# A change to a kernel

A Trainium2 kernel in raw Bass for eight cores. Each change is traced through the code before it is run; then its result is given, and at the end why.

## The inputs

From the reference program:

~~~python
kernel_name = 'mk_prb_d1_jaxref_2048_5848e3'
def setup_inputs(seed: int = 0):
    np.random.seed(seed)
    _w = jnp.asarray
    def _L0_attn_setup():
        import jax, jax.numpy as jnp
        import numpy as np
        HIDDEN = 2048
        NUM_HEADS = 16
        HEAD_DIM = HIDDEN // NUM_HEADS
        SCALE = HEAD_DIM ** (-0.5)
        key = jax.random.key(seed)
        ks = jax.random.split(key, 5)
        B, S = (2, 2048)
        init = HIDDEN ** (-0.5)
        return {'hidden_states': jax.random.normal(ks[0], (B, S, HIDDEN), dtype=jnp.float32), 'Wq': jax.random.normal(ks[1], (HIDDEN, HIDDEN), dtype=jnp.float32) * init, 'Wk': jax.random.normal(ks[2], (HIDDEN, HIDDEN), dtype=jnp.float32) * init, 'Wv': jax.random.normal(ks[3], (HIDDEN, HIDDEN), dtype=jnp.float32) * init, 'Wo': jax.random.normal(ks[4], (HIDDEN, HIDDEN), dtype=jnp.float32) * init}
    _L0_attn_in = _L0_attn_setup()
    def _L0_ffn_setup():
        import jax, jax.numpy as jnp
        import numpy as np
        B_, S, D = (4, 4096, 2048)
        OUT = 2048
        E, R = (8, 16)
        ALPHA = 32.0
        SCALING = ALPHA / R
        key = jax.random.key(seed)
        ks = jax.random.split(key, 6)
        x = jax.random.normal(ks[0], (B_, S, D), dtype=jnp.float32)
        W_base = jax.random.normal(ks[1], (OUT, D), dtype=jnp.float32) * D ** (-0.5)
        b_base = jax.random.normal(ks[2], (OUT,), dtype=jnp.float32) * 0.01
        router_W = jax.random.normal(ks[3], (E, D), dtype=jnp.float32) * D ** (-0.5)
        A = jax.random.normal(ks[4], (E, R, D), dtype=jnp.float32) * D ** (-0.5)
        Bw = jax.random.normal(ks[5], (E, OUT, R), dtype=jnp.float32) * 0.02
        return {'x': x, 'W_base': W_base, 'b_base': b_base, 'router_W': router_W, 'A': A, 'Bw': Bw}
    _L0_ffn_in = _L0_ffn_setup()
    _d = {
        "L0_attn_hidden_states": _L0_attn_in["hidden_states"],
        "L0_attn_Wq": _L0_attn_in["Wq"],
        "L0_attn_Wk": _L0_attn_in["Wk"],
        "L0_attn_Wv": _L0_attn_in["Wv"],
        "L0_attn_Wo": _L0_attn_in["Wo"],
        "L0_ffn_W_base": _L0_ffn_in["W_base"],
        "L0_ffn_b_base": _L0_ffn_in["b_base"],
        "L0_ffn_router_W": _L0_ffn_in["router_W"],
        "L0_ffn_A": _L0_ffn_in["A"],
        "L0_ffn_Bw": _L0_ffn_in["Bw"],
    }
    _x0 = _d["L0_attn_hidden_states"]
    _d["L0_attn_hidden_states"] = jax.random.normal(jax.random.fold_in(jax.random.key(seed), 1), (4, 2048, 2048), dtype=_x0.dtype)
    del _x0
    return _d
~~~

## The kernel

This version passes the check below.

~~~python
import numpy as np
import ml_dtypes
import concourse.bass as bass
import concourse.mybir as mybir
from contextlib import ExitStack
from concourse.bass_utils import run_bass_kernel_spmd
F32 = mybir.dt.float32
BF16 = mybir.dt.bfloat16
AF = mybir.ActivationFunctionType
ALU = mybir.AluOpType
AX = mybir.AxisListType
D = 2048
S = 2048
SO = 1024
H = 16
E = 8
R = 16
NC_ = 16
TW = 256
NX = S // TW
XT = NC_ * TW
NT = S // 128
ER = E * R
AW = ER + E
WC = NC_ * 128
SCALE = 128.0 ** -0.5
SHIFT = -24.0
EPS = 1e-5
LAG = 3
NP = 5
BY_ROW = (5, 6, 7)
PRO = (("V", 0), ("V", 1), ("V", 2), ("V", 3), ("K", 0), ("Q", 0), ("V", 4), ("V", 5), ("V", 6), ("V", 7), ("K", 1),
       ("Q", 1), ("V", 8), ("V", 9), ("V", 10), ("V", 11), ("K", 2), ("V", 12), ("V", 13), ("V", 14), ("K", 3),
       ("V", 15))
def pro_evicted(m):
    n = sum(kind == "V" for kind, _ in PRO[:m + 1])
    return n, m + 1 - n
def slot_units(h):
    if h < 15:
        units = [("K", s, 16) for s in range(4)] + [("Q", s, 16) for s in range(2)]
        if h < 12:
            units += [("V", 4 * (h % 4) + i, 16) for i in range(4)]
        return units
    return [("A", t, 4) for t in range(8)] + [("B", 0, 16), ("T", 0, 2), ("B", 1, 16)]
def ticks_after(h, t):
    total = sum(u[2] for u in slot_units(h))
    steps = 15 if 12 <= h < 15 else 16
    return min(total, -(-total * (t + 1) // steps))
def units_ending(h, t):
    out, at = [], 0
    before = ticks_after(h, t - 1) if t > 0 else 0
    for i, u in enumerate(slot_units(h)):
        at += u[2]
        if before < at <= ticks_after(h, t):
            out.append(i)
    return out
UNITS_BEFORE = [sum(10 if k < 12 else 6 for k in range(h)) for h in range(16)]
def turn(h, t):
    return 16 * h + t + max(h - 1, 0) + (1 if h >= 1 and t >= 2 else 0)
def sum_turn(h):
    return 16 * (h + 1) + 2 + h if h < 15 else turn(15, 15) + 1
def build():
    nc = bass.Bass("TRN2", target_bir_lowering=False)
    x_d = nc.dram_tensor("x", [NX, 128, NC_, TW], F32, kind="ExternalInput").ap()
    wq_d = nc.dram_tensor("wq", [H, 128, WC], F32, kind="ExternalInput").ap()
    wk_d = nc.dram_tensor("wk", [H, 128, WC], F32, kind="ExternalInput").ap()
    wv_d = nc.dram_tensor("wv", [4, 4, 128, WC], F32, kind="ExternalInput").ap()
    wo_d = nc.dram_tensor("wo", [NC_, 128, WC], F32, kind="ExternalInput").ap()
    wb_d = nc.dram_tensor("wb", [NC_, 128, WC], F32, kind="ExternalInput").ap()
    aw_d = nc.dram_tensor("aw", [128, NC_ * AW], F32, kind="ExternalInput").ap()
    bw_d = nc.dram_tensor("bw", [ER, D], F32, kind="ExternalInput").ap()
    bb_d = nc.dram_tensor("bb", [128, NC_], F32, kind="ExternalInput").ap()
    eye_d = nc.dram_tensor("eye", [128, 128], BF16, kind="ExternalInput").ap()
    xt_d = nc.dram_tensor("xt", [len(BY_ROW), 128, 2, D], F32, kind="ExternalInput").ap()
    y_d = nc.dram_tensor("y", [D, SO], F32, kind="ExternalOutput").ap()
    with ExitStack() as top:
        EC = top.enter_context
        def sb(name, shape, dt):
            return EC(nc.sbuf_tensor(name, shape, dt))
        xn_s = sb("xn_s", [128, NX * XT], BF16)
        attn_s = sb("attn_s", [128, H * SO], BF16)
        v_s = sb("v_s", [128, 2 * NT * 512], BF16)
        w_s = sb("w_s", [128, 8 * WC], BF16)
        k_s = sb("k_s", [128, 2 * S], BF16)
        q_s = sb("q_s", [128, 2 * SO], BF16)
        p_s = sb("p_s", [128, NP * SO], BF16)
        sum_s = sb("sum_s", [128, 2 * SO], BF16)
        rec_s = sb("rec_s", [128, SO], F32)
        aw_s = sb("aw_s", [128, NC_ * AW], BF16)
        bw_s = sb("bw_s", [ER, D], BF16)
        hm_s = sb("hm_s", [128, SO], BF16)
        ht_s = sb("ht_s", [128, SO], BF16)
        eye_s = sb("eye_s", [128, 128], BF16)
        mean_s = sb("mean_s", [128, 128], BF16)
        ones_s = sb("ones_s", [128, 128], BF16)
        comb_s = sb("comb_s", [128, 128], BF16)
        r_s = sb("r_s", [128, NT], F32)
        warm_s = sb("warm_s", [128, 1], F32)
        bn_s = sb("bn_s", [128, 2 * 4 * 6], F32)
        mv_s = sb("mv_s", [128, 2 * 2 * len(BY_ROW)], F32)
        lt_s = sb("lt_s", [128, 2], F32)
        ac_s = sb("ac_s", [128, 3], F32)
        dm_s = sb("dm_s", [128, TW], BF16)
        dr_s = sb("dr_s", [128, TW], BF16)
        bb_s = sb("bb_s", [128, NC_], F32)
        mx_s = sb("mx_s", [128, 8], F32)
        mk_s = sb("mk_s", [128, 8 * E], F32)
        c_s = sb("c_s", [128, 3], F32)
        sq_s = attn_s[:, 0:2 * XT]
        scr = attn_s[:, 2 * XT:2 * XT + 16 * TW]
        mp_s = scr[:, 0:2 * TW]
        sp_s = scr[:, 2 * TW:4 * TW]
        ln_s = scr[:, 4 * TW:6 * TW].bitcast(F32)
        mb_s = scr[:, 6 * TW:8 * TW]
        rb_s = scr[:, 8 * TW:16 * TW]
        xt_s = (attn_s[:, 12 * 1024:16 * 1024], attn_s[:, XT:2 * XT])
        stg_s = v_s[:, 0:NT * 512].bitcast(F32)
        P0 = EC(nc.psum_tensor("P0", [128, 1024], F32))
        P1 = EC(nc.psum_tensor("P1", [128, 1024], F32))
        PAV = EC(nc.psum_tensor("PAV", [128, 1024], F32))
        PPJ = EC(nc.psum_tensor("PPJ", [128, 1024], F32))
        PS = (P0, P1)
        def bank(b):
            return (P0, P1, PAV, PPJ)[b // 2][:, (b % 2) * 512:(b % 2 + 1) * 512]
        def sem(name):
            return EC(nc.semaphore(name))
        d_x = [sem(f"d_x{i}") for i in range(2 * NX)]
        d_xt = [sem(f"d_xt{i}") for i in range(len(BY_ROW))]
        d_x2 = [sem(f"d_x2{i}") for i in range(4)]
        d_w0 = [sem(f"d_w0{i}") for i in range(2)]
        d_wv = [sem(f"d_wv{i}") for i in range(4)]
        d_wk = [sem(f"d_wk{i}") for i in range(2)]
        d_wq = [sem(f"d_wq{i}") for i in range(2)]
        d_wo = [sem(f"d_wo{i}") for i in range(8)]
        d_xr = [sem(f"d_xr{i}") for i in range(4)]
        d_y = [sem(f"d_y{i}") for i in range(4)]
        d_aw, d_bw, d_bb, d_eye = (sem(n) for n in ("d_aw", "d_bw", "d_bb", "d_eye"))
        s_bn, s_mv, s_dm, s_dr, s_c2, a_lt, a_rt, a_ac, a_mv = (
            sem(n) for n in ("s_bn", "s_mv", "s_dm", "s_dr", "s_c2", "a_lt", "a_rt", "a_ac", "a_mv"))
        s_const, s_mp, s_mean, s_cen, s_sp, s_r, s_kq, s_xn, s_ev, s_rt, s_coll, s_norm, s_y = (
            sem(n) for n in ("s_const", "s_mp", "s_mean", "s_cen", "s_sp", "s_r", "s_kq", "s_xn", "s_ev", "s_rt",
                             "s_coll", "s_norm", "s_y"))
        a_warm, a_sq, a_ln, a_rstd, a_ev, a_turn, a_rec = (
            sem(n) for n in ("a_warm", "a_sq", "a_ln", "a_rstd", "a_ev", "a_turn", "a_rec"))
        t_m1, t_m2, t_s1, t_s2, t_r, t_pro, t_unit, t_sc, t_av, t_sum, t_base, t_y = (
            sem(n) for n in ("t_m1", "t_m2", "t_s1", "t_s2", "t_r", "t_pro", "t_unit", "t_sc", "t_av", "t_sum",
                             "t_base", "t_y"))
        xn4 = xn_s[:].rearrange("p (t c k) -> p t c k", c=NC_, k=TW)
        def xslice(c, s):
            return xn4[:, 2 * s:2 * s + 2, c, :]
        def xtok(c, t):
            o = (t // 2) * XT + c * TW + (t % 2) * 128
            return xn_s[:, o:o + 128]
        def two(ap):
            return ap.rearrange("p (a b) -> p a b", b=TW)
        def wslot(i):
            return w_s[:, i * WC:(i + 1) * WC]
        def wk(h, c):
            return wslot(4 + 2 * (h % 2))[:, c * 128:(c + 1) * 128]
        def wq(h, c):
            return wslot(5 + 2 * (h % 2))[:, c * 128:(c + 1) * 128]
        def wv(c):
            return w_s[:, c * 512:(c + 1) * 512]
        def kbuf(h):
            return k_s[:, (h % 2) * S:(h % 2 + 1) * S]
        def qbuf(h):
            return q_s[:, (h % 2) * SO:(h % 2 + 1) * SO]
        def vbuf(g, t):
            o = ((g % 2) * NT + t) * 512
            return v_s[:, o:o + 512]
        def pbuf(i):
            return p_s[:, (i % NP) * SO:(i % NP + 1) * SO]
        def sumbuf(h):
            return sum_s[:, (h % 2) * SO:(h % 2 + 1) * SO]
        def ybank(u):
            return bank(((6, 7), (0, 1), (2, 3), (4, 5))[u // 2 % 4][u % 2])
        def xres(u):
            return stg_s[:, (u % 4) * 512:(u % 4 + 1) * 512]
        def yout(u):
            return stg_s[:, (4 + u % 4) * 512:(5 + u % 4) * 512]
        block = EC(nc.Block())
        @block.sync
        def _(e):
            e.dma_start(out=eye_s[:], in_=eye_d).then_inc(d_eye, 16)
            e.dma_start(out=bb_s[:], in_=bb_d).then_inc(d_bb, 16)
            for u in range(32):
                j, s = u // 2, u % 2
                if u == 0:
                    e.wait_ge(t_av, 16 * 12)
                if u >= 4:
                    e.wait_ge(s_y, u - 3)
                e.dma_start(out=two(xres(u)), in_=x_d[2 * s:2 * s + 2, :, j, :].rearrange("t p k -> p t k")
                            ).then_inc(d_xr[u % 4], 16)
        @block.gpsimd
        def _(e):
            def load_x(i):
                for half in range(2):
                    o = i * XT + half * (XT // 2)
                    e.dma_start(out=xn_s[:, o:o + XT // 2].rearrange("p (c k) -> p c k", k=TW),
                                in_=x_d[i, :, half * 8:half * 8 + 8, :]).then_inc(d_x[2 * i + half], 16)
            def load_wv(g):
                for part in range(4):
                    e.dma_start(out=wslot(part), in_=wv_d[g, part]).then_inc(d_wv[part], 16)
            def load_wkq(h):
                e.dma_start(out=wslot(4 + 2 * (h % 2)), in_=wk_d[h]).then_inc(d_wk[h % 2], 16)
                e.dma_start(out=wslot(5 + 2 * (h % 2)), in_=wq_d[h]).then_inc(d_wq[h % 2], 16)
            def load_wo(n):
                src = (wb_d, wo_d)[n % 2][n // 2]
                e.dma_start(out=wslot(n % 8), in_=src).then_inc(d_wo[n % 8], 16)
            load_x(0)
            load_x(1)
            for k in range(2):
                e.dma_start(out=wslot(0)[:, k * 1024:(k + 1) * 1024], in_=wv_d[0, 0][:, k * 1024:(k + 1) * 1024]
                            ).then_inc(d_w0[k], 16)
            for part in range(1, 4):
                e.dma_start(out=wslot(part), in_=wv_d[0, part]).then_inc(d_wv[part], 16)
            load_wkq(0)
            for k in range(4):
                o = 2 * XT + k * (XT // 4)
                e.dma_start(out=xn_s[:, o:o + XT // 4].rearrange("p (c k) -> p c k", k=TW),
                            in_=x_d[2, :, 4 * k:4 * k + 4, :]).then_inc(d_x2[k], 16)
            load_x(3)
            load_x(4)
            for k, i in enumerate(BY_ROW):
                if k == 1:
                    e.wait_ge(t_s1, 4)
                if k == 2:
                    e.wait_ge(s_mv, 2)
                e.dma_start(out=xt_s[k % 2].rearrange("p (t w) -> p t w", w=D), in_=xt_d[k]).then_inc(d_xt[k], 16)
                load_x(i)
            load_wkq(1)
            e.dma_start(out=bw_s[:], in_=bw_d).then_inc(d_bw, 16)
            e.dma_start(out=aw_s[:], in_=aw_d).then_inc(d_aw, 16)
            e.wait_ge(t_pro, len(PRO))
            load_wv(1)
            for h in range(2, H):
                if h >= 3:
                    e.wait_ge(t_unit, UNITS_BEFORE[h - 3] + 6)
                if h == 15:
                    e.wait_ge(t_unit, UNITS_BEFORE[12])
                    for n in range(4):
                        load_wo(n)
                load_wkq(h)
                if h in (6, 10):
                    e.wait_ge(t_unit, UNITS_BEFORE[h - 2])
                    load_wv((h + 2) // 4)
            for n in range(4, 32):
                if n == 4:
                    e.wait_ge(t_unit, UNITS_BEFORE[14])
                if n == 6:
                    e.wait_ge(t_unit, UNITS_BEFORE[15])
                if n >= 8 and n % 2 == 0:
                    e.wait_ge(t_base, (n - 8) // 2 + 1)
                if n >= 8 and n % 2 == 1:
                    e.wait_ge(t_y, n - 7)
                load_wo(n)
        @block.vector
        def _(e):
            e.memset(mean_s[:], 1.0 / D)
            e.memset(ones_s[:], 1.0)
            e.memset(comb_s[:], 1.0 / 32)
            e.memset(c_s[:, 0:1], SHIFT)
            e.memset(c_s[:, 1:2], EPS)
            e.memset(c_s[:, 2:3], 0.0).then_inc(s_const, 1)
            def xchunks(i, half):
                o = i * XT + half * (XT // 2)
                return xn_s[:, o:o + XT // 2].rearrange("p (c k) -> p c k", k=TW)
            def rows(buf, i):
                return buf[:, i * TW:(i + 1) * TW].unsqueeze(1).to_broadcast([128, NC_ // 2, TW])
            def mean_parts(i):
                e.wait_ge(t_m1, i - 2)
                if i >= 4:
                    e.wait_ge(t_m2, i)
                e.tensor_copy(mp_s[:, 0:TW], bank(0)[:, 0:TW]).then_inc(s_mp, 1)
                e.wait_ge(s_mp, 2 * i - 5)
                e.tensor_sub(mp_s[:, TW:2 * TW], bank(0)[:, 0:TW], mp_s[:, 0:TW]).then_inc(s_mp, 1)
            def centre(i):
                e.wait_ge(t_m2, i + 1)
                if i >= 2:
                    e.wait_ge(s_cen, 2 * i - 2)
                e.tensor_copy(mb_s[:, (i % 2) * TW:(i % 2 + 1) * TW], bank(1)[:, 0:TW]).then_inc(s_mean, 1)
                e.wait_ge(s_mean, i + 1)
                if i == 2:
                    for k in range(4):
                        part = xn_s[:, 2 * XT + k * (XT // 4):2 * XT + (k + 1) * (XT // 4)].rearrange(
                            "p (c k) -> p c k", k=TW)
                        e.tensor_sub(part, part, mb_s[:, 0:TW].unsqueeze(1).to_broadcast([128, 4, TW])
                                     ).then_inc(s_cen if k % 2 else s_c2, 1)
                    return
                for half in range(2):
                    if i in BY_ROW:
                        e.wait_ge(d_x[2 * i + half], 16)
                    e.tensor_sub(xchunks(i, half), xchunks(i, half), rows(mb_s, i % 2)).then_inc(s_cen, 1)
            def square_parts(i):
                e.wait_ge(t_s1, i + 1)
                if i >= 1:
                    e.wait_ge(t_s2, i)
                e.tensor_copy(sp_s[:, 0:TW], bank(2)[:, 0:TW]).then_inc(s_sp, 1)
                e.wait_ge(s_sp, 2 * i + 1)
                e.tensor_sub(sp_s[:, TW:2 * TW], bank(2)[:, 0:TW], sp_s[:, 0:TW]).then_inc(s_sp, 1)
            def by_token(i):
                e.wait_ge(t_r, i + 1)
                e.tensor_copy(r_s[:, 2 * i:2 * i + 2], bank(3)[:, TW:TW + 2]).then_inc(s_r, 1)
            def row_moments(i, k):
                n = BY_ROW.index(i)
                if k == 0:
                    e.wait_ge(d_xt[n], 16)
                if n >= 1:
                    e.wait_ge(s_mv, 2 * n)
                for j in range(4):
                    e.bn_stats(out=bn_s[:, (4 * k + j) * 6:(4 * k + j + 1) * 6],
                               in_=xt_s[n % 2][:, k * D + j * 512:k * D + (j + 1) * 512]).then_inc(s_bn, 1)
                e.wait_ge(s_bn, 8 * n + 4 * k + 4)
                o = 2 * (2 * n + k)
                e.bn_aggr(out=mv_s[:, o:o + 2], in_=bn_s[:, 24 * k:24 * k + 24]).then_inc(s_mv, 1)
            def diagonals(i):
                n = BY_ROW.index(i)
                e.wait_ge(d_eye, 16)
                e.wait_ge(s_mv, 2 * n + 1 if i == 7 else 2 * n + 2)
                if i == 7:
                    e.wait_ge(a_mv, 1)
                if n >= 1:
                    e.wait_ge(t_s2, i)
                for k in range(2):
                    o = 2 * (2 * n + k)
                    e.tensor_scalar(dm_s[:, k * 128:(k + 1) * 128], eye_s[:], mv_s[:, o:o + 1], 1.0,
                                    ALU.mult, ALU.mult).then_inc(s_dm, 1)
                e.wait_ge(a_rt, n + 1)
                for k in range(2):
                    e.tensor_scalar(dr_s[:, k * 128:(k + 1) * 128], eye_s[:], r_s[:, 2 * i + k:2 * i + k + 1], 1.0,
                                    ALU.mult, ALU.mult).then_inc(s_dr, 1)
            def evict_kq(kind, s):
                m = PRO.index((kind, s))
                e.wait_ge(t_pro, m + 1)
                e.wait_ge(a_rstd, 2 * s + 2)
                dst = kbuf(0) if kind == "K" else qbuf(0)
                e.tensor_mul(dst[:, s * 512:(s + 1) * 512], bank(4 + m % 4), rb_s[:, s * 512:(s + 1) * 512]
                             ).then_inc(s_kq, 1)
            def scale(i):
                e.wait_ge(t_pro, (6, 6, 12, 12, 17, 17, 22, 22)[i])
                e.wait_ge(a_rstd, i + 1)
                if i not in BY_ROW:
                    e.wait_ge(a_sq, 2 * i + 2)
                e.wait_ge(s_cen, 2 * i + 2)
                for half in range(2):
                    e.tensor_mul(xchunks(i, half), xchunks(i, half), rows(rb_s, i)).then_inc(s_xn, 1)
            centre(0)
            centre(1)
            square_parts(0)
            square_parts(1)
            by_token(0)
            by_token(1)
            evict_kq("K", 0)
            evict_kq("Q", 0)
            centre(2)
            mean_parts(3)
            centre(3)
            square_parts(2)
            mean_parts(4)
            by_token(2)
            square_parts(3)
            centre(4)
            row_moments(5, 0)
            by_token(3)
            evict_kq("K", 1)
            square_parts(4)
            row_moments(5, 1)
            evict_kq("Q", 1)
            diagonals(5)
            centre(5)
            by_token(4)
            row_moments(6, 0)
            row_moments(6, 1)
            scale(0)
            diagonals(6)
            centre(6)
            evict_kq("K", 2)
            row_moments(7, 0)
            diagonals(7)
            centre(7)
            scale(1)
            evict_kq("K", 3)
            for i in range(2, NX):
                scale(i)
            def collapse(g):
                h, t = g // 16, g % 16
                e.wait_ge(a_turn, turn(h, t) + 1)
                if t == 0:
                    if h >= 2:
                        e.wait_ge(t_sum, h - 1)
                    e.tensor_copy(sumbuf(h), pbuf(g)).then_inc(s_coll, 1)
                else:
                    e.wait_ge(s_coll, g)
                    e.tensor_add(sumbuf(h), sumbuf(h), pbuf(g)).then_inc(s_coll, 1)
            def normalise(h):
                e.wait_ge(a_rec, h + 1)
                e.wait_ge(t_av, 16 * (h + 1))
                e.tensor_mul(attn_s[:, h * SO:(h + 1) * SO], PAV[:], rec_s[:]).then_inc(s_norm, 1)
            def evict(h, i):
                kind, idx, _ = slot_units(h)[i]
                n = UNITS_BEFORE[h] + (8 if kind == "T" else i)
                src = bank(7 if kind == "T" else 6 + n % 2)
                e.wait_ge(t_unit, n + 1)
                if kind == "K":
                    e.wait_ge(t_sc, 16 * h)
                    e.tensor_copy(kbuf(h + 1)[:, idx * 512:(idx + 1) * 512], src).then_inc(s_ev, 1)
                if kind == "Q":
                    e.wait_ge(t_sc, 16 * h)
                    e.tensor_copy(qbuf(h + 1)[:, idx * 512:(idx + 1) * 512], src).then_inc(s_ev, 1)
                if kind == "V":
                    g = h // 4 + 1
                    if g >= 2:
                        e.wait_ge(t_av, 64 * (g - 1))
                    e.tensor_copy(vbuf(g, idx), src).then_inc(s_ev, 1)
                if kind == "A":
                    mk = mk_s[:, idx * E:(idx + 1) * E]
                    e.reduce_max(mx_s[:, idx:idx + 1], src[:, ER:AW], axis=AX.X).then_inc(s_rt, 1)
                    e.wait_ge(s_rt, 2 * idx + 1)
                    e.tensor_scalar(mk, src[:, ER:AW], mx_s[:, idx:idx + 1], 2.0,
                                    ALU.is_equal, ALU.mult).then_inc(s_rt, 1)
                    e.wait_ge(s_rt, 2 * idx + 2)
                    e.tensor_mul(hm_s[:, idx * 128:(idx + 1) * 128].rearrange("p (a b) -> p a b", b=R),
                                 src[:, 0:ER].rearrange("p (a b) -> p a b", b=R),
                                 mk.unsqueeze(2).to_broadcast([128, E, R])).then_inc(s_ev, 1)
                if kind == "T":
                    e.tensor_copy(ht_s[:], src.bitcast(BF16)).then_inc(s_ev, 1)
            for h in range(H):
                for t in range(16):
                    if h + t > 0:
                        collapse(16 * h + t - 1)
                    for i in units_ending(h, t):
                        if slot_units(h)[i][0] != "B":
                            evict(h, i)
                    if h >= 1 and t == 2:
                        normalise(h - 1)
            collapse(255)
            normalise(15)
            e.wait_ge(d_bb, 16)
            for u in range(31):
                j = u // 2
                e.wait_ge(t_y, u + 1)
                e.wait_ge(d_xr[u % 4], 16 * (u // 4 + 1))
                if u >= 4:
                    e.wait_ge(d_y[u % 4], 16 * (u // 4))
                e.scalar_tensor_tensor(yout(u), ybank(u), bb_s[:, j:j + 1], xres(u),
                                       ALU.add, ALU.add).then_inc(s_y, 1)
            for half in range(2):
                part = slice(half * TW, (half + 1) * TW)
                e.wait_ge(t_y, 32 + half)
                if half == 0:
                    e.wait_ge(d_xr[3], 16 * 8)
                    e.wait_ge(d_y[3], 16 * 7)
                e.scalar_tensor_tensor(yout(31)[:, part], ybank(31 + half)[:, 0:TW], bb_s[:, 15:16],
                                       xres(31)[:, part], ALU.add, ALU.add).then_inc(s_y, 1)
        @block.scalar
        def _(e):
            e.wait_ge(s_const, 1)
            e.activation(warm_s[:], c_s[:, 2:3], AF.Exp, bias=c_s[:, 2:3]).then_inc(a_warm, 1)
            def square(i):
                for half in range(2):
                    e.wait_ge(s_cen, 2 * i + half + 1)
                    if i >= 2:
                        e.wait_ge(t_s1, i - 1)
                    o, q = i * XT + half * (XT // 2), (i % 2) * XT + half * (XT // 2)
                    e.activation(sq_s[:, q:q + XT // 2], xn_s[:, o:o + XT // 2], AF.Square,
                                 bias=c_s[:, 2:3]).then_inc(a_sq, 1)
            def rstd(i):
                e.wait_ge(t_s2, i + 1)
                if i >= 1:
                    e.wait_ge(a_rstd, i)
                e.activation(ln_s, bank(3)[:, 0:TW], AF.Ln, bias=c_s[:, 1:2]).then_inc(a_ln, 1)
                e.wait_ge(a_ln, i + 1)
                e.activation(rb_s[:, i * TW:(i + 1) * TW], ln_s, AF.Exp, bias=c_s[:, 2:3],
                             scale=-0.5).then_inc(a_rstd, 1)
            def last_row_moments():
                rows, o = xt_s[0][:, D:2 * D], 2 * (2 * 2 + 1)
                e.wait_ge(d_xt[2], 16)
                e.activation(rows, rows, AF.Copy, accum_out=ac_s[:, 0:1]).then_inc(a_ac, 1)
                e.wait_ge(a_ac, 1)
                e.activation(mv_s[:, o:o + 1], ac_s[:, 0:1], AF.Copy, scale=1.0 / D).then_inc(a_ac, 1)
                e.activation(ac_s[:, 1:2], ac_s[:, 0:1], AF.Copy, scale=-1.0 / D).then_inc(a_ac, 1)
                e.wait_ge(a_ac, 3)
                e.activation(rows, rows, AF.Square, bias=ac_s[:, 1:2], accum_out=ac_s[:, 2:3]).then_inc(a_ac, 1)
                e.wait_ge(a_ac, 4)
                e.activation(mv_s[:, o + 1:o + 2], ac_s[:, 2:3], AF.Copy, scale=1.0 / D).then_inc(a_mv, 1)
            def row_rstd(i):
                n = BY_ROW.index(i)
                e.wait_ge(s_mv, 2 * n + 1 if i == 7 else 2 * n + 2)
                if i == 7:
                    e.wait_ge(a_mv, 1)
                if n >= 1:
                    e.wait_ge(a_rt, n)
                e.activation(lt_s[:], mv_s[:, 4 * n:4 * n + 4].rearrange("p (k v) -> p k v", v=2)[:, :, 1], AF.Ln,
                             bias=c_s[:, 1:2]).then_inc(a_lt, 1)
                e.wait_ge(a_lt, n + 1)
                e.activation(r_s[:, 2 * i:2 * i + 2], lt_s[:], AF.Exp, bias=c_s[:, 2:3], scale=-0.5).then_inc(a_rt, 1)
            def spread_rstd(i):
                e.wait_ge(t_s2, i + 1)
                e.activation(rb_s[:, i * TW:(i + 1) * TW], bank(2)[:, 0:TW], AF.Copy).then_inc(a_rstd, 1)
            def evict_v(*tiles):
                for t in tiles:
                    m = PRO.index(("V", t))
                    e.wait_ge(t_pro, m + 1)
                    if t // 2 not in BY_ROW:
                        e.wait_ge(s_r, t // 2 + 1)
                    else:
                        e.wait_ge(a_rt, BY_ROW.index(t // 2) + 1)
                    e.activation(vbuf(0, t), bank(4 + m % 4), AF.Copy, scale=r_s[:, t:t + 1]).then_inc(a_ev, 1)
            square(0)
            square(1)
            rstd(0)
            rstd(1)
            evict_v(0, 1, 2, 3)
            square(2)
            square(3)
            rstd(2)
            evict_v(4, 5)
            rstd(3)
            square(4)
            evict_v(6, 7)
            row_rstd(5)
            rstd(4)
            spread_rstd(5)
            evict_v(8, 9, 10)
            row_rstd(6)
            evict_v(11)
            spread_rstd(6)
            last_row_moments()
            evict_v(12)
            row_rstd(7)
            spread_rstd(7)
            evict_v(13, 14, 15)
            def recip(h):
                e.wait_ge(t_sum, h + 1)
                if h >= 1:
                    e.wait_ge(s_norm, h)
                e.activation(rec_s[:], PS[sum_turn(h) % 2][:], AF.Ln, bias=c_s[:, 2:3]).then_inc(a_turn, 1)
                e.wait_ge(a_turn, sum_turn(h) + 1)
                e.activation(rec_s[:], rec_s[:], AF.Exp, bias=c_s[:, 2:3], scale=-1.0).then_inc(a_rec, 1)
            for h in range(H):
                for t in range(16):
                    g = 16 * h + t
                    e.wait_ge(t_sc, g + 1)
                    if g >= NP:
                        e.wait_ge(t_av, g - NP + 1)
                        e.wait_ge(s_coll, g - NP + 1)
                    e.activation(pbuf(g), PS[turn(h, t) % 2][:], AF.Exp, bias=c_s[:, 0:1],
                                 scale=SCALE).then_inc(a_turn, 1)
                    if h >= 1 and t == 1:
                        recip(h - 1)
            recip(15)
            for u in range(31):
                j, s = u // 2, u % 2
                e.wait_ge(s_y, u + 1)
                e.dma_start(out=y_d[j * 128:(j + 1) * 128, s * 512:(s + 1) * 512], in_=yout(u)
                            ).then_inc(d_y[u % 4], 16)
            for half in range(2):
                o = SO - 2 * TW + half * TW
                e.wait_ge(s_y, 32 + half)
                e.dma_start(out=y_d[15 * 128:16 * 128, o:o + TW], in_=yout(31)[:, half * TW:(half + 1) * TW]
                            ).then_inc(d_y[3], 16)
            for i in range(4):
                e.wait_ge(d_y[i], 16 * (9 if i == 3 else 8))
        @block.tensor
        def _(e):
            e.wait_ge(s_const, 1)
            def quarter(out, c):
                return out[32 * (c % 4):32 * (c % 4) + 32, 0:TW]
            def spin(n):
                for _ in range(n):
                    e.matmul(bank(7)[:, 0:128], lhsT=ones_s[:], rhs=ones_s[:], start=True, stop=True)
            def mean_whole(i):
                if i >= 1:
                    e.wait_ge(s_mean, i)
                for c in range(NC_):
                    if i == 1 and c == 8:
                        spin(20)
                    if i == 2 and c % 4 == 0:
                        e.wait_ge(d_x2[c // 4], 16)
                    if i < 2 and c % 8 == 0:
                        e.wait_ge(d_x[2 * i + c // 8], 16)
                    last = e.matmul(bank(1)[:, 0:TW], lhsT=mean_s[:], rhs=xn4[:, i, c, :],
                                    start=(c == 0), stop=(c == NC_ - 1))
                last.then_inc(t_m2, 1)
            def mean_parts(i):
                if i >= 4:
                    e.wait_ge(s_mp, 2)
                for c in range(NC_):
                    if c % 8 == 0:
                        e.wait_ge(d_x[2 * i + c // 8], 16)
                    last = e.matmul(quarter(bank(0), c), lhsT=mean_s[:, 0:32], rhs=xn4[:, i, c, :],
                                    start=(c < 4), stop=(c >= NC_ - 4), tile_position=(0, 32 * (c % 4)))
                last.then_inc(t_m1, 1)
            def mean(i):
                e.wait_ge(s_mean, i)
                for k in range(2):
                    e.wait_ge(s_mp, 2 * (i - 3) + k + 1)
                    last = e.matmul(bank(1)[:, 0:TW], lhsT=comb_s[:], rhs=mp_s[:, k * TW:(k + 1) * TW],
                                    start=(k == 0), stop=(k == 1))
                last.then_inc(t_m2, 1)
            def square_parts(i):
                if i >= 1:
                    e.wait_ge(s_sp, 2 * i)
                for c in range(NC_):
                    if c % 8 == 0:
                        e.wait_ge(a_sq, 2 * i + c // 8 + 1)
                    o = (i % 2) * XT + c * TW
                    last = e.matmul(quarter(bank(2), c), lhsT=mean_s[:, 0:32], rhs=sq_s[:, o:o + TW],
                                    start=(c < 4), stop=(c >= NC_ - 4), tile_position=(0, 32 * (c % 4)))
                last.then_inc(t_s1, 1)
            def variance(i):
                if i >= 1:
                    e.wait_ge(a_ln, i)
                    e.wait_ge(s_r, i)
                for k in range(2):
                    e.wait_ge(s_sp, 2 * i + k + 1)
                    last = e.matmul(bank(3)[:, 0:TW], lhsT=comb_s[:], rhs=sp_s[:, k * TW:(k + 1) * TW],
                                    start=(k == 0), stop=(k == 1))
                last.then_inc(t_s2, 1)
            def by_token(i):
                e.wait_ge(a_rstd, i + 1)
                for k in range(2):
                    o = i * TW + k * 128
                    last = e.matmul(bank(3)[:, TW + k:TW + k + 1], lhsT=rb_s[0:1, o:o + 128], rhs=ones_s[0:1, 0:1],
                                    start=True, stop=True)
                last.then_inc(t_r, 1)
            def spread(i):
                n = BY_ROW.index(i)
                e.wait_ge(s_mean, i)
                e.wait_ge(s_dm, 2 * n + 2)
                e.matmul(bank(1)[:, 0:TW], lhsT=ones_s[:], rhs=dm_s[:], start=True, stop=True).then_inc(t_m2, 1)
                if n == 0:
                    e.wait_ge(s_sp, 10)
                else:
                    e.wait_ge(a_rstd, i)
                e.wait_ge(s_dr, 2 * n + 2)
                e.matmul(bank(2)[:, 0:TW], lhsT=ones_s[:], rhs=dr_s[:], start=True, stop=True).then_inc(t_s2, 1)
            def pro_bank(m):
                if m >= 4:
                    v, kq = pro_evicted(m - 4)
                    if PRO[m - 4][0] == "V":
                        e.wait_ge(a_ev, v)
                    else:
                        e.wait_ge(s_kq, kq)
                return bank(4 + m % 4)
            def pro_v(t):
                out = pro_bank(PRO.index(("V", t)))
                for c in range(NC_):
                    if t in (4, 5) and c % 8 == 0:
                        e.wait_ge(s_c2, c // 8 + 1)
                    if t in (4, 5) and c % 8 == 4:
                        e.wait_ge(s_cen, 5 + c // 8)
                    if t not in (4, 5) and c % 8 == 0:
                        e.wait_ge(s_cen, 2 * (t // 2) + c // 8 + 1)
                    last = e.matmul(out, lhsT=xtok(c, t), rhs=wv(c), start=(c == 0), stop=(c == NC_ - 1))
                    if c == NC_ - 1:
                        last.then_inc(t_pro, 1)
                    if c == 7:
                        yield
            def pro_kq(kind, s):
                out = pro_bank(PRO.index((kind, s)))
                e.wait_ge(s_cen, 4 * s + 4)
                w = wk if kind == "K" else wq
                for c in range(NC_):
                    last = e.matmul(two(out), lhsT=w(0, c), rhs=xslice(c, s), start=(c == 0), stop=(c == NC_ - 1))
                    if c == NC_ - 1:
                        last.then_inc(t_pro, 1)
                    if c == 7:
                        yield
            def both(unit):
                for _ in unit:
                    pass
            mean_whole(0)
            mean_whole(1)
            outs = [pro_bank(t) for t in range(4)]
            for c in range(4):
                if c % 2 == 0:
                    e.wait_ge(d_w0[c // 2], 16)
                for t in range(2):
                    if c == 0:
                        e.wait_ge(s_cen, 1)
                    e.matmul(outs[t], lhsT=xtok(c, t), rhs=wv(c), start=(c == 0), stop=False)
            for part in range(4):
                if part >= 1:
                    e.wait_ge(d_wv[part], 16)
                for t in range(2 if part == 0 else 0, 4):
                    if part == 2 and t == 2:
                        by_token(0)
                    if part % 2 == 0:
                        e.wait_ge(s_cen, 2 * (t // 2) + part // 2 + 1)
                    for c in range(4 * part, 4 * part + 4):
                        last = e.matmul(outs[t], lhsT=xtok(c, t), rhs=wv(c), start=(c == 0), stop=(c == NC_ - 1))
                    if part == 3:
                        last.then_inc(t_pro, 1)
                if part == 0:
                    square_parts(0)
                if part == 1:
                    variance(0)
                    square_parts(1)
                if part == 2:
                    variance(1)
            e.wait_ge(d_wk[0], 16)
            both(pro_kq("K", 0))
            by_token(1)
            e.wait_ge(d_wq[0], 16)
            both(pro_kq("Q", 0))
            mean_whole(2)
            both(pro_v(4))
            mean_parts(3)
            unit = pro_v(5)
            next(unit)
            mean(3)
            both(unit)
            square_parts(2)
            unit = pro_v(6)
            next(unit)
            variance(2)
            both(unit)
            mean_parts(4)
            unit = pro_v(7)
            next(unit)
            by_token(2)
            square_parts(3)
            mean(4)
            both(unit)
            variance(3)
            both(pro_kq("K", 1))
            by_token(3)
            unit = pro_kq("Q", 1)
            next(unit)
            square_parts(4)
            both(unit)
            unit = pro_v(8)
            next(unit)
            variance(4)
            both(unit)
            spread(5)
            unit = pro_v(9)
            next(unit)
            by_token(4)
            both(unit)
            both(pro_v(10))
            both(pro_v(11))
            unit = pro_kq("K", 2)
            next(unit)
            spread(6)
            both(unit)
            both(pro_v(12))
            unit = pro_v(13)
            next(unit)
            spread(7)
            both(unit)
            both(pro_v(14))
            both(pro_kq("K", 3))
            both(pro_v(15))
            def base(j, s, out):
                n = 2 * j
                e.wait_ge(d_wo[n % 8], 16 * (n // 8 + 1))
                for c in range(NC_):
                    last = e.matmul(two(out), lhsT=wslot(n % 8)[:, c * 128:(c + 1) * 128], rhs=xslice(c, s),
                                    start=(c == 0), stop=False)
                    if c == NC_ - 1 and s == 1:
                        last.then_inc(t_base, 1)
                    yield
            def fill(h):
                for i, (kind, idx, _) in enumerate(slot_units(h)):
                    n = UNITS_BEFORE[h] + (8 if kind == "T" else i)
                    if kind == "B":
                        e.wait_ge(s_ev, UNITS_BEFORE[15] + 7 + 2 * idx)
                        yield from base(0, idx, ybank(idx))
                        continue
                    out = bank(7 if kind == "T" else 6 + n % 2)
                    if n < 2:
                        e.wait_ge(a_ev, pro_evicted(len(PRO) - 4 + n)[0])
                    else:
                        e.wait_ge(s_ev, n - 1)
                    if kind == "K":
                        if idx == 0:
                            e.wait_ge(d_wk[(h + 1) % 2], 16 * ((h + 1) // 2 + 1))
                        if h == 0:
                            e.wait_ge(s_xn, 4 * idx + 4)
                        for c in range(NC_):
                            last = e.matmul(two(out), lhsT=wk(h + 1, c), rhs=xslice(c, idx),
                                            start=(c == 0), stop=(c == NC_ - 1))
                            if c == NC_ - 1:
                                last.then_inc(t_unit, 1)
                            yield
                    if kind == "Q":
                        if idx == 0:
                            e.wait_ge(d_wq[(h + 1) % 2], 16 * ((h + 1) // 2 + 1))
                        for c in range(NC_):
                            last = e.matmul(two(out), lhsT=wq(h + 1, c), rhs=xslice(c, idx),
                                            start=(c == 0), stop=(c == NC_ - 1))
                            if c == NC_ - 1:
                                last.then_inc(t_unit, 1)
                            yield
                    if kind == "V":
                        if idx == 0:
                            for part in range(4):
                                e.wait_ge(d_wv[part], 16 * (h // 4 + (1 if part == 0 else 2)))
                        for c in range(NC_):
                            last = e.matmul(out, lhsT=xtok(c, idx), rhs=wv(c), start=(c == 0), stop=(c == NC_ - 1))
                            if c == NC_ - 1:
                                last.then_inc(t_unit, 1)
                            yield
                    if kind == "A":
                        if idx == 0:
                            e.wait_ge(d_aw, 16)
                        for c in range(NC_):
                            last = e.matmul(out[:, 0:AW], lhsT=xtok(c, idx), rhs=aw_s[:, c * AW:(c + 1) * AW],
                                            start=(c == 0), stop=(c == NC_ - 1))
                            if c == NC_ - 1:
                                last.then_inc(t_unit, 1)
                            if c % 4 == 3:
                                yield
                    if kind == "T":
                        e.wait_ge(d_eye, 16)
                        e.wait_ge(s_ev, UNITS_BEFORE[15] + 8)
                        for t in range(8):
                            last = e.transpose(out.bitcast(BF16)[:, t * 128:(t + 1) * 128],
                                               hm_s[:, t * 128:(t + 1) * 128], eye_s[:])
                            if t == 7:
                                last.then_inc(t_unit, 1)
                            if t % 4 == 3:
                                yield
            def scores(h, t):
                if t == 0:
                    if h == 0:
                        e.wait_ge(s_kq, 6)
                        e.wait_ge(s_mean, NX)
                    else:
                        e.wait_ge(s_ev, UNITS_BEFORE[h - 1] + 6)
                if turn(h, t) == 1:
                    e.wait_ge(s_r, 5)
                if turn(h, t) >= 2:
                    e.wait_ge(a_turn, turn(h, t) - 1)
                for s in range(2):
                    last = e.matmul(PS[turn(h, t) % 2][:, s * 512:(s + 1) * 512],
                                    lhsT=kbuf(h)[:, t * 128:(t + 1) * 128], rhs=qbuf(h)[:, s * 512:(s + 1) * 512],
                                    start=True, stop=True)
                last.then_inc(t_sc, 1)
            def weighted(g):
                h, t = g // 16, g % 16
                e.wait_ge(a_turn, turn(h, t) + 1)
                if t == 0:
                    if h == 0:
                        e.wait_ge(a_ev, NT)
                    else:
                        e.wait_ge(s_norm, h)
                        if h % 4 == 0:
                            e.wait_ge(s_ev, UNITS_BEFORE[h])
                for s in range(2):
                    last = e.matmul(PAV[:, s * 512:(s + 1) * 512],
                                    lhsT=vbuf(h // 4, t)[:, (h % 4) * 128:(h % 4 + 1) * 128],
                                    rhs=pbuf(g)[:, s * 512:(s + 1) * 512], start=(t == 0), stop=(t == 15))
                last.then_inc(t_av, 1)
            def row_sums(h):
                e.wait_ge(s_coll, 16 * (h + 1))
                e.wait_ge(a_turn, sum_turn(h) - 1)
                for s in range(2):
                    last = e.matmul(PS[sum_turn(h) % 2][:, s * 512:(s + 1) * 512], lhsT=ones_s[:],
                                    rhs=sumbuf(h)[:, s * 512:(s + 1) * 512], start=True, stop=True)
                last.then_inc(t_sum, 1)
            for h in range(H):
                work = fill(h)
                for t in range(16):
                    g = 16 * h + t
                    scores(h, t)
                    ticks = ticks_after(h, t) - (ticks_after(h, t - 1) if t > 0 else 0)
                    for k in range(ticks):
                        if h >= 1 and t == 1 and k == ticks // 2:
                            row_sums(h - 1)
                        next(work)
                    if g >= LAG:
                        weighted(g - LAG)
                for _ in work:
                    pass
            weighted(253)
            weighted(254)
            e.wait_ge(a_turn, turn(15, 15) + 1)
            for _ in base(1, 0, ybank(2)):
                pass
            weighted(255)
            row_sums(15)
            for _ in base(1, 1, ybank(3)):
                pass
            e.wait_ge(d_bw, 16)
            for u in range(31):
                j, s = u // 2, u % 2
                out = ybank(u)
                if u >= 4:
                    if u == 4:
                        e.wait_ge(a_turn, sum_turn(15) + 1)
                    if u >= 8:
                        e.wait_ge(s_y, u - 7)
                    for _ in base(j, s, out):
                        pass
                e.matmul(out, lhsT=bw_s[:, j * 128:(j + 1) * 128], rhs=ht_s[:, s * 512:(s + 1) * 512],
                         start=False, stop=False)
                n = 2 * j + 1
                e.wait_ge(d_wo[n % 8], 16 * (n // 8 + 1))
                for h in range(H):
                    if u == 0 and h == H - 1:
                        e.wait_ge(s_norm, H)
                    last = e.matmul(out, lhsT=wslot(n % 8)[:, h * 128:(h + 1) * 128],
                                    rhs=attn_s[:, h * SO + s * 512:h * SO + (s + 1) * 512],
                                    start=False, stop=(h == H - 1))
                last.then_inc(t_y, 1)
            for half in range(2):
                e.wait_ge(s_y, 24 + half)
                out = ybank(31 + half)[:, 0:TW]
                o = SO - 2 * TW + half * TW
                for c in range(NC_):
                    e.matmul(out, lhsT=wslot(30 % 8)[:, c * 128:(c + 1) * 128], rhs=xn4[:, 2 + half, c, :],
                             start=(c == 0), stop=False)
                e.matmul(out, lhsT=bw_s[:, 15 * 128:16 * 128], rhs=ht_s[:, o:o + TW], start=False, stop=False)
                for h in range(H):
                    last = e.matmul(out, lhsT=wslot(31 % 8)[:, h * 128:(h + 1) * 128],
                                    rhs=attn_s[:, h * SO + o:h * SO + o + TW], start=False, stop=(h == H - 1))
                last.then_inc(t_y, 1)
    return nc
def _heads(w):
    w = np.asarray(w, np.float32).reshape(NC_, 128, NC_, 128)
    return np.ascontiguousarray(w.transpose(0, 3, 2, 1)).reshape(NC_, 128, WC)
def kernel(L0_attn_hidden_states, L0_attn_Wq, L0_attn_Wk, L0_attn_Wv,
           L0_attn_Wo, L0_ffn_W_base, L0_ffn_b_base, L0_ffn_router_W,
           L0_ffn_A, L0_ffn_Bw):
    x = np.asarray(L0_attn_hidden_states, dtype=np.float32)
    B = x.shape[0]
    wv = np.asarray(L0_attn_Wv, np.float32).reshape(4, 512, 4, 4, 128)
    aw = np.concatenate([np.asarray(L0_ffn_A, np.float32).reshape(ER, D),
                         np.asarray(L0_ffn_router_W, np.float32)], axis=0)
    shared = {
        "wq": _heads(L0_attn_Wq),
        "wk": _heads(L0_attn_Wk),
        "wv": np.ascontiguousarray(wv.transpose(0, 2, 4, 3, 1)).reshape(4, 4, 128, WC),
        "wo": _heads(L0_attn_Wo),
        "wb": _heads(L0_ffn_W_base),
        "aw": np.ascontiguousarray(aw.reshape(AW, NC_, 128).transpose(2, 1, 0)).reshape(128, NC_ * AW),
        "bw": np.ascontiguousarray(np.asarray(L0_ffn_Bw, np.float32).transpose(0, 2, 1).reshape(ER, D)),
        "bb": np.ascontiguousarray(np.asarray(L0_ffn_b_base, np.float32).reshape(NC_, 128).T),
        "eye": np.eye(128, dtype=ml_dtypes.bfloat16),
    }
    in_maps = []
    for core in range(2 * B):
        b, g = divmod(core, 2)
        seq = np.roll(x[b], -g * SO, axis=0)
        m = dict(shared)
        m["xt"] = np.ascontiguousarray(np.stack([seq[i * TW:(i + 1) * TW].reshape(2, 128, D).transpose(1, 0, 2)
                                                 for i in BY_ROW]))
        m["x"] = np.ascontiguousarray(seq.reshape(NX, TW, NC_, 128).transpose(0, 3, 2, 1))
        in_maps.append(m)
    nc = build()
    res = run_bass_kernel_spmd(nc, in_maps, core_ids=list(range(2 * B)))
    out = np.empty((B, S, D), dtype=np.float32)
    for core in range(2 * B):
        b, g = divmod(core, 2)
        out[b, g * SO:(g + 1) * SO] = res.results[core]["y"].T
    return out
~~~

## The check

Each version is built for the chip and then run in the instruction-level simulator with its race detector on. The run must end, and the outputs must be finite and agree with the reference within bounds. A version can fail by a data race, a semaphore race, a deadlock, NaN or inf, wrong values, a read of memory that it has not written, or a refusal by the build. The simulator fills memory that was never written with NaN and refuses most reads of bytes that still belong to an earlier tile.

## Change 1, to the kernel above

~~~diff
--- before.py
+++ after.py
@@ -114,6 +114,7 @@
         mb_s = scr[:, 6 * TW:8 * TW]
         rb_s = scr[:, 8 * TW:16 * TW]
         xt_s = (attn_s[:, 12 * 1024:16 * 1024], attn_s[:, XT:2 * XT])
+        xf_s = attn_s[:, 12 * 1024:16 * 1024].bitcast(F32)
         stg_s = v_s[:, 0:NT * 512].bitcast(F32)
         P0 = EC(nc.psum_tensor("P0", [128, 1024], F32))
         P1 = EC(nc.psum_tensor("P1", [128, 1024], F32))
@@ -126,6 +127,7 @@
             return EC(nc.semaphore(name))
         d_x = [sem(f"d_x{i}") for i in range(2 * NX)]
         d_xt = [sem(f"d_xt{i}") for i in range(len(BY_ROW))]
+        d_xf = [sem(f"d_xf{i}") for i in range(2)]
         d_x2 = [sem(f"d_x2{i}") for i in range(4)]
         d_w0 = [sem(f"d_w0{i}") for i in range(2)]
         d_wv = [sem(f"d_wv{i}") for i in range(4)]
@@ -135,8 +137,8 @@
         d_xr = [sem(f"d_xr{i}") for i in range(4)]
         d_y = [sem(f"d_y{i}") for i in range(4)]
         d_aw, d_bw, d_bb, d_eye = (sem(n) for n in ("d_aw", "d_bw", "d_bb", "d_eye"))
-        s_bn, s_mv, s_dm, s_dr, s_c2, a_lt, a_rt, a_ac, a_mv = (
-            sem(n) for n in ("s_bn", "s_mv", "s_dm", "s_dr", "s_c2", "a_lt", "a_rt", "a_ac", "a_mv"))
+        s_bn, s_mv, s_dm, s_dr, s_c2, s_xf, a_xf, a_lt, a_rt, a_ac, a_mv = (
+            sem(n) for n in ("s_bn", "s_mv", "s_dm", "s_dr", "s_c2", "s_xf", "a_xf", "a_lt", "a_rt", "a_ac", "a_mv"))
         s_const, s_mp, s_mean, s_cen, s_sp, s_r, s_kq, s_xn, s_ev, s_rt, s_coll, s_norm, s_y = (
             sem(n) for n in ("s_const", "s_mp", "s_mean", "s_cen", "s_sp", "s_r", "s_kq", "s_xn", "s_ev", "s_rt",
                              "s_coll", "s_norm", "s_y"))
@@ -181,6 +183,8 @@
         block = EC(nc.Block())
         @block.sync
         def _(e):
+            e.dma_start(out=xf_s[:, 0:1024].rearrange("p (c k) -> p c k", k=TW), in_=x_d[0, :, 0:4, :]
+                        ).then_inc(d_xf[0], 16)
             e.dma_start(out=eye_s[:], in_=eye_d).then_inc(d_eye, 16)
             e.dma_start(out=bb_s[:], in_=bb_d).then_inc(d_bb, 16)
             for u in range(32):
@@ -207,7 +211,8 @@
             def load_wo(n):
                 src = (wb_d, wo_d)[n % 2][n // 2]
                 e.dma_start(out=wslot(n % 8), in_=src).then_inc(d_wo[n % 8], 16)
-            load_x(0)
+            e.dma_start(out=xn_s[:, XT // 2:XT].rearrange("p (c k) -> p c k", k=TW), in_=x_d[0, :, 8:16, :]
+                        ).then_inc(d_x[1], 16)
             load_x(1)
             for k in range(2):
                 e.dma_start(out=wslot(0)[:, k * 1024:(k + 1) * 1024], in_=wv_d[0, 0][:, k * 1024:(k + 1) * 1024]
@@ -222,6 +227,9 @@
             load_x(3)
             load_x(4)
             for k, i in enumerate(BY_ROW):
+                if k == 0:
+                    e.wait_ge(s_xf, 1)
+                    e.wait_ge(a_xf, 1)
                 if k == 1:
                     e.wait_ge(t_s1, 4)
                 if k == 2:
@@ -344,6 +352,8 @@
                 e.wait_ge(s_cen, 2 * i + 2)
                 for half in range(2):
                     e.tensor_mul(xchunks(i, half), xchunks(i, half), rows(rb_s, i)).then_inc(s_xn, 1)
+            e.wait_ge(d_xf[0], 16)
+            e.tensor_copy(xn_s[:, 0:1024], xf_s[:, 0:1024]).then_inc(s_xf, 1)
             centre(0)
             centre(1)
             square_parts(0)
@@ -454,6 +464,8 @@
                                        xres(31)[:, part], ALU.add, ALU.add).then_inc(s_y, 1)
         @block.scalar
         def _(e):
+            e.dma_start(out=xf_s[:, 1024:2048].rearrange("p (c k) -> p c k", k=TW), in_=x_d[0, :, 4:8, :]
+                        ).then_inc(d_xf[1], 16)
             e.wait_ge(s_const, 1)
             e.activation(warm_s[:], c_s[:, 2:3], AF.Exp, bias=c_s[:, 2:3]).then_inc(a_warm, 1)
             def square(i):
@@ -506,6 +518,8 @@
                     else:
                         e.wait_ge(a_rt, BY_ROW.index(t // 2) + 1)
                     e.activation(vbuf(0, t), bank(4 + m % 4), AF.Copy, scale=r_s[:, t:t + 1]).then_inc(a_ev, 1)
+            e.wait_ge(d_xf[1], 16)
+            e.activation(xn_s[:, 1024:2048], xf_s[:, 1024:2048], AF.Copy).then_inc(a_xf, 1)
             square(0)
             square(1)
             rstd(0)
@@ -577,7 +591,11 @@
                         spin(20)
                     if i == 2 and c % 4 == 0:
                         e.wait_ge(d_x2[c // 4], 16)
-                    if i < 2 and c % 8 == 0:
+                    if i == 0 and c == 0:
+                        e.wait_ge(s_xf, 1)
+                    if i == 0 and c == 4:
+                        e.wait_ge(a_xf, 1)
+                    if i < 2 and c % 8 == 0 and i + c > 0:
                         e.wait_ge(d_x[2 * i + c // 8], 16)
                     last = e.matmul(bank(1)[:, 0:TW], lhsT=mean_s[:], rhs=xn4[:, i, c, :],
                                     start=(c == 0), stop=(c == NC_ - 1))
~~~

### Trace

1. The hunks, in order:
   - `xf_s` is a new F32 view of `attn_s` columns 12288..16383.
   - `d_xf[0..1]` are two new DMA semaphores.
   - `s_xf, a_xf` join a tuple unpacking and its list of names.
   - The sync queue gets a DMA of x block 0, chunks 0..3, into `xf_s[:, 0:1024]`, with `d_xf[0]`.
   - On gpsimd, `load_x(0)` becomes only its second half, with `d_x[1]`.
   - On gpsimd, the `BY_ROW` loop at k = 0 gains waits on `s_xf` and `a_xf`.
   - Vector gains a wait on `d_xf[0]` and a `tensor_copy` into `xn_s[:, 0:1024]`.
   - Scalar gets a DMA of chunks 4..7 into `xf_s[:, 1024:2048]`, with `d_xf[1]`.
   - Scalar also gets an AF.Copy into `xn_s[:, 1024:2048]`.
   - Tensor's `mean_whole` waits change for i = 0.

2. The view. `attn_s` has 16·1024 = 16384 bf16 columns, so columns 12288..16383 are 4096 bf16, or 2048 F32 columns. The two DMAs use 0..1023 and 1024..2047, which fits exactly. Does the view overlap other early users? `sq_s` is 0..8191. `scr` starts at 2·4096 = 8192 and spans 16·256 = 4096, ending at 12287. `xt_s[1]` is 4096..8191. Only `xt_s[0]` shares the bytes. The view starts at byte 24576 of its tensor, a multiple of 4. No SBUF is added.

3. The semaphore tuples. The target list is s_bn, s_mv, s_dm, s_dr, s_c2, s_xf, a_xf, a_lt, a_rt, a_ac, a_mv, and the string list has the same eleven names in the same order. `d_xf` is used only with indices 0 and 1. The named total is 98 (51 in the lists down to `d_y`, then 4, 11, 13, 7 and 12), against the 256 per NeuronCore that the Trainium skill's overview gives.

4. The new DMAs. `x_d[0, :, 0:4, :]` has shape [128, 4, 256] in F32. `xf_s[:, 0:1024]` rearranged with k = 256 is [128, 4, 256] in F32. Is there a cast on a hardware queue? The Trainium skill's DMA page allows a cast during DMA only from GpSimd. Here both sides are F32, so SP and ACT are legal issuers. The casts move to `tensor_copy` and AF.Copy, F32 SBUF to bf16 SBUF. The one DMA that still casts, `xn_s[:, XT // 2:XT]` from `x_d[0, :, 8:16, :]`, stays on gpsimd; its shape is [128, 8, 256] on both sides.

5. Who still waits on `d_x[0]`, which nothing increments now? The waits on `d_x` are:
   - `mean_whole`: the condition `i < 2 and c % 8 == 0 and i + c > 0` gives index 1 at (0, 8), index 2 at (1, 0) and index 3 at (1, 8). At (0, 0) it is skipped.
   - `mean_parts(3)` and `mean_parts(4)`: indices 6..9.
   - `centre` for i in `BY_ROW`: indices 10..15.

   Index 0 is never waited on, and each of the others keeps its increment: `d_x[1]` from the new half load, the rest from `load_x`. No wait is orphaned.

6. First reads of block 0 by tensor. `xn4[:, 0, c, :]` is columns 256c..256c+255.
   - c = 0..3 reads 0..1023, written by vector's copy; `e.wait_ge(s_xf, 1)` stands before c = 0.
   - c = 4..7 reads 1024..2047, written by scalar's copy; `e.wait_ge(a_xf, 1)` stands before c = 4.
   - c = 8..15 reads 2048..4095; `d_x[1]` ≥ 16 stands before c = 8.

   Chunk order in `xf_s` follows x chunks 0..7, so column 256c holds chunk c in both layouts. The values are the same x rounded to bf16.

7. Vector's side. `e.wait_ge(d_xf[0], 16)` precedes the copy, and the full 16 comes from one DMA on one semaphore, so all its data has landed. Next is `centre(0)`, which rewrites `xn_s[:, 0:2048]` in place. Could its `tensor_sub` read scalar's part early, or overtake the copy on its own engine? `e.wait_ge(t_m2, 1)` is met by the last of the sixteen matmuls, issued after the waits on `s_xf`, `a_xf` and `d_x[1]`. The Trainium skill's PSUM page says matmuls start and complete in program order. So all three writers and the tensor reads are complete. The memsets before the copy touch other tensors, and `s_const` comes ahead of the new wait, so the waits of tensor and scalar on `s_const` are not held up by it.

8. Scalar's side. The DMA is issued first, ahead of `s_const`; its target has no earlier user. The warm activation is untouched. `e.wait_ge(d_xf[1], 16)` precedes the AF.Copy, which reads `xf_s[:, 1024:2048]`. The following `square(0)` reads `xn_s[:, 0:2048]` only after `s_cen` ≥ 1, which comes through `centre(0)` and so after `a_xf` by step 7.

9. Reuse of the staging bytes. At k = 0 gpsimd writes `xt_s[0]`, all 4096 bf16 columns, which overlays both halves of `xf_s`. Could that overwrite a DMA in flight or a copy still reading? `s_xf` ≥ 1 is incremented by the copy that reads the first half, itself behind `d_xf[0]` = 16; `a_xf` ≥ 1 covers the second half the same way. Both the staging write and the staging read are therefore ordered before the DMA. At k = 2 the same buffer is rewritten later on the same queue, behind `s_mv` ≥ 2, and `last_row_moments` uses it behind `d_xt[2]`. `normalise(12)` and later heads write these columns far past the prologue.

10. Is there a cycle? Gpsimd's new waits stand after the loads of block 0's second half, block 1, the first weights, head 0's K and Q, block 2, block 3 and block 4. The copies need only the sync and scalar DMAs, which have no wait in front of them, and vector and scalar wait on nothing from gpsimd before the copies except nothing at all beyond `s_const`. Tensor's first waits are `s_const`, `s_xf`, `a_xf`, `d_x[1]`; none depends on the `BY_ROW` loads. No cycle exists.

11. Semaphore meaning. `s_xf`, `a_xf`, `d_xf[0]` and `d_xf[1]` each have exactly one increment, waited on at its full value. No two in-flight DMAs share one. The counts of `s_cen`, `s_mean`, `a_sq` and `a_ev` are unchanged, since the copies use their own semaphores. `eye` and `bb` follow the new DMA on the sync queue with their own semaphores, and nothing relies on queue order there.

12. Vector's F32 copy may take the port pair that GpSimd shares. The Trainium skill's SBUF page makes that a delay for descriptor writing and not a fault; the copy ends on its own.

13. Weighing. No fault was found. The riskiest new access is the `xt_d[0]` load over the staging area, closed by `e.wait_ge(s_xf, 1)` and `e.wait_ge(a_xf, 1)` at k = 0. The next is `centre(0)` over scalar's half, closed by `t_m2` behind `e.wait_ge(a_xf, 1)`. The forecast is that the version passes.

Verdict before the run: it passes the check (chance of passing: 95 in 100).

### Result

The version passed the check. It also gave the right result on a Trainium2 chip.

## Why change 1 passed

A near version failed with a data race:

~~~text
RaceCondition: Single-core race (core 0)
WRITE(attn_s) without proper synchronization with prior op READ(attn_s) which is DVE instruction #7, but this WRITE is only synchronized with DVE instructions through #0. The current op is SDMA packets on SWDGE queue 0 (qPoolDynamic) engines 0,1,2,3,4,5,6,7,8,9,10,11,12,13,14,15 (#18 on engine 0).
Prior Instruction I-269 : DVE TensorCopy out=[dt.bfloat16@xn_s_set:[[32768, 128], [1, 1024]]] in=[dt.float32@attn_s_set+6144:[[8192, 128], [1, 1024]]]  update:S[s_xf]++1
[cut]
~~~

From that version to this one:

~~~diff
--- before.py
+++ after.py
@@ -228,4 +228,7 @@
             load_x(4)
             for k, i in enumerate(BY_ROW):
+                if k == 0:
+                    e.wait_ge(s_xf, 1)
+                    e.wait_ge(a_xf, 1)
                 if k == 1:
                     e.wait_ge(t_s1, 4)
~~~

The place that could most easily have broken is the reuse of the staging bytes. `xf_s` and `xt_s[0]` are the same `attn_s` columns 12288 to 16383, and at k = 0 the gpsimd queue loads `xt_d[0]` over them. What orders that write after both copies is `e.wait_ge(s_xf, 1)` and `e.wait_ge(a_xf, 1)`. Each semaphore is incremented once, by the copy that reads its half of `xf_s`, and each copy first waits for its `d_xf` at 16. A met wait therefore means that the half has landed and been read.

The near version lacks exactly these lines. Its message names the DVE TensorCopy that reads `attn_s_set+6144`, 1024 float32 columns, and carries `S[s_xf]++1`. Float32 column 6144 is bf16 column 12288, the start of `xf_s`. The write is on `qPoolDynamic`, synchronised with DVE only through #0. The message does not name the DMA, but only the three `xt_d` loads write `attn_s` from that queue. The k = 1 load targets columns 4096 to 8191, and the k = 2 load waits for `s_mv` to reach 2, which vector raises after the copy, so it is the `xt_d[0]` load.

The ScalarE half needs `a_xf` by the same code reasoning; dropping only that wait is not run. The rule comes from the code and the message: a DMA that reuses bytes must wait for the compute instructions on other engines that last read them.

The trace in hindsight. The forecast was right, and step 9 decided it: the k = 0 load is ordered behind both copies, which is the pair that the near version's message reports for DVE.

Step 4 is false in "The one DMA that still casts": `load_x(1)`, the block 2 quarters and the weight loads also cast F32 to BF16, all from gpsimd, so legality is unaffected. Step 10 is false in "nothing from gpsimd before the copies except nothing at all beyond `s_const`": `s_const` is incremented by vector's last memset, so scalar's wait on it is no gpsimd dependence, and the absence of a cycle stands.

The semaphore total of 98 recounts. The pass settles that no race or deadlock was found in the checked run. No step rested on left-out lines.

To carry over. When a staging view aliases a buffer that a later DMA fills, find every engine that reads the staged bytes and check that the DMA's queue waits, before the DMA is issued, on each reader's own semaphore or on one that is raised only after that reader has finished.
